# A change to a kernel

A Trainium2 kernel in raw Bass. Each change is traced through the code before it is run; then its result is given, and at the end why.

## The inputs

From the reference program:

~~~python
kernel_name = 'mk_gnn_preln_d4_gnn_r16_d17c29'
~~~

The reference program's inputs, by name, type and shape:

~~~text
x: float32 [6250, 256]
src: int32 [106250]
dst: int32 [106250]
edge_type_8: int32 [106250]
L0_gnn_Wq: float32 [256, 256]
L0_gnn_bq: float32 [256]
L0_gnn_Wk: float32 [256, 256]
L0_gnn_bk: float32 [256]
L0_gnn_Wv: float32 [256, 256]
L0_gnn_bv: float32 [256]
L1_gnn_W_in: float32 [256, 256]
L1_gnn_b_in: float32 [256]
L1_gnn_W_out: float32 [256, 256]
L1_gnn_b_out: float32 [256]
L1_gnn_W_ih: float32 [768, 512]
L1_gnn_b_ih: float32 [768]
L1_gnn_W_hh: float32 [768, 256]
L1_gnn_b_hh: float32 [768]
L2_gnn_weight: float32 [8, 256, 256]
L2_gnn_sl_w: float32 [256, 256]
L2_gnn_sl_b: float32 [256]
L3_gnn_W: float32 [256, 256]
L3_gnn_att_src: float32 [8, 32]
L3_gnn_att_dst: float32 [8, 32]
L3_gnn_bias: float32 [256]
L3_gnn_gamma: float32 [256]
L3_gnn_beta: float32 [256]
~~~

## The kernel

This version passes the check below. Parts that the changes do not touch are left out, as marked.

~~~python
from contextlib import ExitStack
import numpy as np
import concourse.bass as bass
from concourse import mybir
F32, I32, U8, BF16 = mybir.dt.float32, mybir.dt.int32, mybir.dt.uint8, mybir.dt.bfloat16
ALU, ACT, AX = mybir.AluOpType, mybir.ActivationFunctionType, mybir.AxisListType
DVE = mybir.EngineType.DVE
PE = mybir.EngineType.PE
P = 128
N, D, HEADS, DH, RELS, EDGES = 6250, 256, 8, 32, 8, 106250
TILES = 50
NP = TILES * P
COLS = 16 * -(-EDGES // (16 * P))
SLOTS = 880
GROUP = 8
RING = 16
HELD = 3 * GROUP
ITERS = SLOTS // RING
ACCW = D + HEADS
KHW = D + 1
SUMW = ACCW + HEADS
# ... lines 22 to 27 left out
assert P * COLS + (TILES - 1) * (P - 1) < (SLOTS + 1) * P and SLOTS % RING == 0 and 3 * SLOTS % HELD == 0
# ... lines 29 to 45 left out
    def wait(self, n=None):
# ... lines 47 to 53 left out
def build(nc, ctx, a, out):
    def sb(name, shape, dt=F32):
        return ctx.enter_context(nc.sbuf_tensor(name, shape, dt))
    def sem(name):
        return ctx.enter_context(nc.semaphore(name))
    def dram(name, shape, dt=F32):
        return nc.dram_tensor(name, shape, dt).ap()
# ... lines 61 to 66 left out
    def tile_rows(table, t, width=None):
        return table[bass.ds(t * P, P), :] if width is None else table[bass.ds(t * P, P), 0:width]
# ... lines 69 to 79 left out
    rows = sb("rows", [P, RING, ROW])
    oh = sb("oh", [P, 2, GROUP, P])
# ... lines 82 to 106 left out
    psum = ctx.enter_context(nc.psum_tensor("psum", [P, 8, 512], F32))
    stage = sem("stage")
    ring = [sem(f"ring{b}") for b in range(RING)]
# ... lines 110 to 168 left out
    def const_sync(sp):
        for to, name in ((u_dst, "dst"), (u_src, "src"), (u_typ, "typ")):
            sp.dma_start(to, a[name].rearrange("p c -> (p c)").rearrange("(r k) -> r k", k=KEYS)).then_inc(loaded, 16)
# ... lines 172 to 175 left out
    def const_gpsimd(pool):
        g = nc.gpsimd
        for b in range(RING):
            pool.dma_start(oh[:, 0, b, 0:8] if b < GROUP else oh[:, 1, b - GROUP, 0:8],
# ... lines 180 to 191 left out
        for b in range(RING):
# ... lines 193 to 212 left out
    def merge(c, to, of, d, flip=False, hi=None):
        v = nc.vector
        lo, hi = blocks(of, d)[:, :, 0], blocks(of, d)[:, :, 1] if hi is None else hi
        to_lo, to_hi = blocks(to, d)[:, :, 0], blocks(to, d)[:, :, 1]
# ... lines 217 to 339 left out
    def reload_sync(sp):
        sp.wait_ge(flags_set, 1)
        for to, of in ((breaks_on, on16), (breaks_back, back16)):
            sp.dma_start(to.rearrange("(g s) e -> g s e", s=GROUP), of).then_inc(flags_out, 16)
# ... lines 344 to 410 left out
    def carve(*shape, part=P, of=flat):
        size = int(np.prod(shape))
        at = place[0]
        place[0] += 2 * size
        assert place[0] <= of.shape[1]
# ... lines 416 to 429 left out
        def both(i, final=False):
# ... lines 431 to 475 left out
    def project(to, p, w, width, at, size, bias=None):
        for k in range(2):
            mm = nc.tensor.matmul(to, ht[p][:, k * P:(k + 1) * P], w[:, k * width + at:k * width + at + size],
                                  start=k == 0, stop=bias is None and k == 1)
        if bias is not None:
            mm = nc.tensor.matmul(to, ones16, bias, start=False, stop=True)
        return mm
    def load_weights(sp, *pairs):
        for to, of in pairs:
            sp.dma_start(to, of).then_inc(weights_sem, 16)
# ... lines 486 to 490 left out
    def l0_sync(sp):
# ... lines 492 to 495 left out
        def store_hots(first, to):
            for g in range(first, to):
# ... lines 498 to 541 left out
            for g in made[1 if t + 1 < TILES else 0:]:
                hot(g)
            dve.wait_ge(proj_ps, now(t // 2, t % 2))
            nc.vector.tensor_copy(kh3[:, t:t + 1, 0:D].rearrange("p a f -> p (a f)"),
                                  psum[:, 4 + t % 2, 0:D]).then_inc(dve_evac, 1)
    def l0_scalar(act):
        def prepare(i, p):
            root(act, i, p)
            turned_relu(act, i, p)
        def step(i, p, ni, np_):
            if ni is not None:
                prepare(ni, np_)
            act.wait_ge(qv_ps, now(i, p))
            act.wait_ge(out_a[p], 16 * (i + 1))
            nc.scalar.mul(qv[p][:, 0:D], psum[:, 2 + p, 0:D], scale_q)
            nc.scalar.copy(heads_of(qv[p][:, D:]), by_head(psum[:, 2 + p, D:2 * D])).then_inc(a_ready, 1)
        for p in range(2):
            nc.scalar.copy(ends_of(qv[p][:, D:]), ones[:, 0:HEADS])
        prepare(0, 0)
        tile_loop(act, 0, step)
    def l0_tensor(pe):
        def step(i, p, ni, np_):
            pe.wait_ge(ht_ready, now(i, p))
            pe.wait_ge(a_ready, prev(i, p))
            project(psum[:, 2 + p, :], p, wts, W0, 0, 2 * D, brow[:, 0:2 * D]).then_inc(qv_ps, 1)
            if ni is not None:
                turn(pe, ni, np_)
            pe.wait_ge(dve_evac, prev(i, p))
            project(psum[:, 4 + p, 0:D], p, wts, W0, 2 * D, D, brow[:, 2 * D:3 * D]).then_inc(proj_ps, 1)
        pe.wait_ge(weights_sem, 16)
        turn(pe, 0, 0)
        tile_loop(pe, 0, step)
    HOTS = 6
    hot_made, hots_out = sem("hot_made"), [sem(f"hots_out{b}") for b in range(HOTS)]
    oht_flat = oht[:, :, :, :].rearrange("p h g e -> p (h g e)")
    hot_at = [oh[:, b // 2, 4 * (b % 2):4 * (b % 2) + 4].rearrange("p g e -> p (g e)") for b in range(4)]
    hot_buf = [ap.bitcast(BF16) for ap in (*hot_at, oht_flat[:, W0:W0 + 512], oht_flat[:, W0 + 512:W0 + 1024])]
    stage_of(sync=l0_sync, vector=l0_vector, scalar=l0_scalar, tensor=l0_tensor)
    oh_ready, agg_done, acc_done = sem("oh_ready"), sem("agg_done"), sem("acc_done")
    def gather(pool, j, b, table, width, index):
        pool.wait_ge(agg_done, prev(j, b, RING))
        nc.gpsimd.indirect_dma_start(rows[:, b, 0:width], None, table,
                                     bass.IndirectOffsetOnAxis(index, 0)).then_inc(ring[b], 16)
    more_ring = [sem(f"more_ring{b}") for b in range(HELD - RING)]
    AT_ONCE = 4
    def row_landed(m):
        use, b = divmod(m, HELD)
        return (ring[b], landed(ITERS + use)) if b < RING else (more_ring[b - RING], 16 * (use + 1))
    def held_rows(width):
        return flat[:, 0:HELD * width].rearrange("p (r w) -> p r w", w=width)
    def gather_ahead(pool, m, to, table, index):
        if m >= HELD and m % AT_ONCE == 0:
            pool.wait_ge(agg_done, RING + SLOTS + m - HELD + AT_ONCE)
        nc.gpsimd.indirect_dma_start(to, None, table,
                                     bass.IndirectOffsetOnAxis(index, 0)).then_inc(row_landed(m)[0], 16)
    def slot_tiles(engine, s0, count=RING, of=tile_i):
        _, tiles = nc.values_load_multi_w_load_instructions(
            of[0:1, bass.ds(s0, count)], engines=[engine], min_val=0, max_val=TILES - 1,
            skip_runtime_bounds_check_because="a minimum with TILES - 1 made them")
        return tiles
    def slot_places(engine, s0, count, of, start, each):
        _, places = nc.values_load_multi_w_load_instructions(
            of[0:1, bass.ds(s0, count)], engines=[engine], min_val=start, max_val=start + 4 * (TILES - 1) * each,
            skip_runtime_bounds_check_because="a minimum with TILES - 1 made the tiles that they are made of")
        return [p.with_bounds(min_val=start, max_val=start + 4 * (TILES - 1) * each, guaranteed_mod_val=start % 4,
                              out_of_modulus=4) - start for p in places]
    def acc_places(s0, count):
        return slot_places(DVE, s0, count, acc_at_i, ACC_AT, SUMW)
    def at_place(table, place, width):
        return table[:, :].bitcast(U8)[:, bass.ds(place, 4 * width)].bitcast(F32)
    def one_hots(dve, j, s0, h, to=oh, local=dl):
        if to is oh:
            dve.wait_ge(agg_done, prev(j, h * GROUP + GROUP - 1, RING))
        nc.vector.tensor_tensor(
            to[:, h], iota_row[:, :].unsqueeze(1).to_broadcast([P, GROUP, P]),
            local[:, bass.ds(s0 + h * GROUP, GROUP)].unsqueeze(2).to_broadcast([P, GROUP, P]),
            ALU.is_equal).then_inc(oh_ready, 1)
    def aggregate(pe, j, b, row, banks=(6, 7)):
        pe.wait_ge(acc_done, now(j, b - len(banks), RING))
        nc.tensor.matmul(psum[:, banks[b % len(banks)], 0:row.shape[1]], oh[:, b // GROUP, b % GROUP], row,
                         start=True, stop=True).then_inc(agg_done, 1)
    def accumulate(dve, j, b, place, width, banks=(6, 7), sums=acc):
        dve.wait_ge(agg_done, now(j, b, RING))
        dve.wait_ge(acc_done, now(j, b - 1, RING))
        to = at_place(sums, place, width)
        nc.vector.tensor_tensor(to, to, psum[:, banks[b % len(banks)], 0:width], ALU.add).then_inc(acc_done, 1)
    oht_ps, oht_sb, wide_ready = sem("oht_ps"), sem("oht_sb"), sem("wide_ready")
    inherit_ready = sem("inherit_ready")
    key_ps, pair_used = sem("key_ps"), sem("pair_used")
    score_ready, score_ps = sem("score_ready"), sem("score_ps")
    alpha_ready = sem("alpha_ready")
    weight_ready, msg_ready, mark_ready = sem("weight_ready"), sem("msg_ready"), sem("mark_ready")
    row_ps, bound_ps, diff_ps, fall_ps = sem("row_ps"), sem("bound_ps"), sem("diff_ps"), sem("fall_ps")
    within_ready, bound_ready, across_ready = sem("within_ready"), sem("bound_ready"), sem("across_ready")
    begun, group_in = sem("begun"), [sem(f"group_in{h}") for h in range(2)]
    GH = GROUP * HEADS
    def keep_warm(bank, count):
        busy = ident[:, :].bitcast(BF16).unsqueeze(1).to_broadcast([P, 2, 2 * P])
        for _ in range(count):
            nc.tensor.matmul(bank, ones[:, :].bitcast(BF16)[:, 0:P], busy, start=True, stop=True)
    def dot_attention():
        banks = (1, 5, 6, 7)
        groups = [(j, h) for j in range(ITERS) for h in range(2)]
        vat = D
        dot_at = [0]
        def place_of(size, part=P, count=2):
            at = dot_at[0]
            dot_at[0] += count * size
            assert dot_at[0] <= 4000
            return [wts[0:part, at + k * size:at + (k + 1) * size] for k in range(count)]
        LINK = 2 * GROUP
        oh16 = [b.bitcast(BF16).rearrange("p (g e) -> p g e", e=P) for b in place_of(GROUP * P // 2)]
        breaks16 = [b.bitcast(BF16) for b in place_of(P // 2 + 1)]
        padded = place_of(3 * GH)
        score = [b[:, GH:2 * GH] for b in padded]
        within, across = place_of(P), place_of(P)
        running = place_of(P, part=GH)
        link = place_of(HEADS * LINK + 1, part=1)
        onward, bound = place_of(HEADS * LINK, part=1), place_of(HEADS * LINK, part=1)
        first_link = place_of(1, part=1)
        inherited, alpha = place_of(HEADS, part=1), place_of(HEADS)
        ident16 = place_of(P // 2, count=1)[0].bitcast(BF16)
        flipped, paired = place_of(P, count=2)
        negated = place_of(GH, count=1)[0]
        ps_turn = psum[:, 0, :].bitcast(BF16)
        ps_pair = lambda q: psum[:, 2 + q % 2, :]
        ps_score = psum[:, 4, 0:P]
        ps_diff = psum[:, 4, P:P + GH]
        ps_row = psum[0:1, 4, 2 * P:3 * P]
        ps_bound, ps_fall = psum[0:GH, 4, 400:402], psum[:, 0, 0:HEADS]
        def by_link(ap):
            return ap.rearrange("p (h q) -> p h q", q=LINK)
        def at(g):
            return groups[g] if g < len(groups) else None
        def slot(j, h):
            return j * RING + h * GROUP
        def nth(j, h):
            return 2 * j + h + 1
        def group_rows(h):
            return rows[:, h * GROUP:(h + 1) * GROUP, :]
        def value_heads(h):
            return group_rows(h)[:, :, vat:vat + ACCW].rearrange("p s (h d) -> p s h d", d=HW)
        def on_gpsimd(pool):
            for j in range(ITERS):
                for b in range(RING):
                    s = j * RING + b
                    gather(pool, j, b, qv_tab, ROW, src_i[:, s:s + 1])
        def on_sync(sp):
            for j, h in groups:
                g = nth(j, h) - 1
                if j > 0:
                    sp.wait_ge(oht_ps, now(j - 1, h))
                    sp.wait_ge(wide_ready, nth(j - 1, h))
                sp.dma_start(oh16[h].rearrange("p g e -> p (g e)"),
                             hots[g * P:(g + 1) * P, :]).then_inc(group_in[h], 16)
                if j > 0:
                    sp.wait_ge(across_ready, nth(j - 1, h))
                for k, of in enumerate((breaks_on, breaks_back)):
                    sp.dma_start(breaks16[h][k * GH:(k + 1) * GH, 0:P], of[g * GROUP:(g + 1) * GROUP, :].unsqueeze(0)
                                 .to_broadcast([HEADS, GROUP, P])).then_inc(group_in[h], 16)
        def turn_hot(pe, j, h):
            pe.wait_ge(group_in[h], 48 * (j + 1))
            pe.wait_ge(oht_sb, now(j, h - 1))
            for b in range(GROUP):
# ... lines 706 to 721 left out
        def keep_busy(pe, j, h, q, count):
            pe.wait_ge(pair_used, now(j, 4 * h + q, 8))
            keep_warm(ps_pair(q), count)
# ... lines 725 to 736 left out
        def fall_of_node(pe, j, h):
            pe.wait_ge(wide_ready, nth(j, h))
            pe.wait_ge(oht_sb, min(now(j, h + 1), now(ITERS - 1, 1)))
            node = oh[0:1, h, 0]
            nc.tensor.matmul(ps_fall, node, by_link(bound[h])[:, :, 0], start=True, stop=False)
            nc.tensor.matmul(ps_fall, node, inherited[h], start=False, stop=True).then_inc(fall_ps, 1)
        def sums_of(pe, j, h, slots):
            pe.wait_ge(wide_ready, nth(j, h))
            for s in slots:
                if s % 2 == 0:
                    pe.wait_ge(msg_ready, now(j, 4 * h + s // 2, 8))
                aggregate(pe, j, h * GROUP + s, rows[:, h * GROUP + s, vat:vat + ACCW], banks)
# ... lines 749 to 794 left out
        def widen(act, j, h):
            act.wait_ge(group_in[h], 48 * (j + 1))
            act.wait_ge(agg_done, prev(j, h * GROUP + GROUP - 1, RING))
            nc.scalar.copy(oh[:, h].rearrange("p g e -> p (g e)"),
# ... lines 799 to 873 left out
        def lower_sums(dve, c, j, h, place):
            dve.wait_ge(alpha_ready, now(j, h))
            dve.wait_ge(acc_done, now(j, h * GROUP - 1, RING))
# ... lines 877 to 885 left out
        def add(dve, j, h, s, places):
            accumulate(dve, j, h * GROUP + s, places[s], ACCW, banks)
# ... lines 888 to 902 left out
        def on_vector(dve):
# ... lines 904 to 946 left out
            dve.wait_ge(acc_done, now(ITERS - 1, RING - 1, RING))
        stage_of(sync=on_sync, gpsimd=on_gpsimd, tensor=on_tensor, scalar=on_scalar, vector=on_vector)
    edge_ps, top_ps = sem("edge_ps"), sem("top_ps")
    def edge_attention():
        THIRDS = HELD // GROUP
        groups = range(SLOTS // GROUP)
        banks = (1, 3, 5, 6, 7)
        before, slots_before = len(groups), 4 * SLOTS
        edge_at = [0]
        def place_of(size, part=P, count=2):
            at = edge_at[0]
            edge_at[0] += count * size
            assert edge_at[0] <= wts.shape[1]
# ... lines 960 to 988 left out
        def summed(n):
            return RING + slots_before + n + 1
# ... lines 991 to 1055 left out
        def fall_of_node(pe, g):
            pe.wait_ge(wide_ready, nth(g))
            pe.wait_ge(oht_sb, done(min(g + 1, groups[-1])))
            node = oh[0:1, g % 2, 0]
# ... lines 1060 to 1068 left out
        def sums_of(pe, g, slots):
            pe.wait_ge(wide_ready, nth(g))
            for s in slots:
# ... lines 1072 to 1074 left out
                pe.wait_ge(acc_done, summed(n - len(banks)))
                nc.tensor.matmul(psum[:, banks[n % len(banks)], 0:SUMW], oh[:, g % 2, s], held(n),
                                 start=True, stop=True).then_inc(agg_done, 1)
        def keep_busy(count):
            keep_warm(psum[:, 2, :], count)
# ... lines 1080 to 1123 left out
        def widen(act, g):
# ... lines 1125 to 1127 left out
            nc.scalar.copy(oh[:, g % 2].rearrange("p g e -> p (g e)"),
# ... lines 1129 to 1201 left out
        def lower_sums(dve, c, g, place):
            dve.wait_ge(alpha_ready, done(g))
            dve.wait_ge(acc_done, summed(g * GROUP - 1))
# ... lines 1205 to 1214 left out
        def add(dve, g, s, places):
            n = g * GROUP + s
            dve.wait_ge(agg_done, summed(n))
            dve.wait_ge(acc_done, summed(n - 1))
            to = at_place(acc, places[s], SUMW)
            nc.vector.tensor_tensor(to, to, psum[:, banks[n % len(banks)], 0:SUMW], ALU.add).then_inc(acc_done, 1)
# ... lines 1221 to 1235 left out
        def on_vector(dve):
# ... lines 1237 to 1243 left out
            for g in groups:
                more = g + 1 in groups
                if g % 2 == 0:
                    places = acc_places(g * GROUP, RING)
# ... lines 1248 to 1271 left out
            dve.wait_ge(acc_done, summed(SLOTS - 1))
# ... lines 1273 to 1275 left out
    x1b = [row for _ in range(2) for row in carve(D)]
    x1_out = hots_out[0:4]
    def uses_of(k, before, buffers=4):
# ... lines 1279 to 1531 left out
            yield "turn", (2 * m + 1, at)
            for _ in range(3):
                yield None
            dve.wait_ge(upper_kept, n + 2)
            merge(c, keys[1 - at], ps_cols(1), KEYS // 2, hi=upper(1, KEYS // 2))
            at = 1 - at
            for d in (1 << b for b in reversed(range(FIRST_K - 1))):
                yield None
                merge(c, keys[1 - at], keys[at], d)
                at = 1 - at
        assert at == SORTED
        dve.sem_inc(cols_ready, 1)
        yield "slots", 0
        for _ in range(3):
            yield None
        dve.wait_ge(slots_turned, 2)
        c.then(v.tensor_copy(slot_f.rearrange("p (g s) -> p g s", s=GROUP), by_slot(0)))
        yield None
        c.step(v.tensor_scalar(out_src_i, slot_i, (1 << NODE_BIT) - 1, None, ALU.bitwise_and))
        c.step(v.tensor_scalar(tile1_s, slot_i, TILE_BIT, None, ALU.logical_shift_right))
        yield None
        c.then(v.tensor_scalar(local_i, slot_i, NODE_BIT, 255, ALU.logical_shift_right, ALU.bitwise_and))
        c.step(v.tensor_copy(out_dl, local_i))
        c.then(v.tensor_scalar(out_at_i, tile1_s[64:65, :], -1.0, float(TILES - 1), ALU.add, ALU.min))
        c.then(v.tensor_scalar(out_at_i, out_at_i, 4.0 * KHW, float(KH_AT), ALU.mult, ALU.add))
        yield None
        for k in range(5):
            c.step(v.memset(kh3[:, 10 * k:10 * (k + 1), :], 0.0))
            yield None
        c.wait()
        dve.sem_inc(by_source, 1)
    part_tab = dram("part_tab", [NP, 4 * D])
    l1_rows = held_rows(KHW + 3)
    spare = flat[:, HELD * (KHW + 3):HELD * (KHW + 3) + 8 * D].rearrange("p (c f) -> p c f", f=D)
    g_h = wts[:, 0:D]
    g_turned = [spare[:, 2 * p:2 * p + 2] for p in range(2)]
    g_part = [spare[:, 4:8], parts[:, :].rearrange("p (c f) -> p c f", f=D)]
    marks6 = small[:, 28:40].rearrange("p (q c) -> p q c", q=2)
    g_max = small[:, 40:42]
    marks_row = [wts[0:6, 2272 + 64 * p:2272 + 64 * (p + 1)].bitcast(BF16) for p in range(2)]
    h_in, part_out = [sem("h_in0"), sem("h_in1")], [sem("part_out0"), sem("part_out1")]
    half_ready, half_ps, half_sb = sem("half_ready"), sem("half_ps"), sem("half_sb")
    part_ps, part_sb = sem("part_ps"), sem("part_sb")
    EACH = SLOTS // TILES
    W2 = RELS * D + D
    w2_rows, b2_rows = acc[:, 0:2 * W2], acc[:, 2 * W2 + 2 * RELS * D:2 * W2 + 2 * RELS * D + D]
    hwb = [acc[:, 2 * W2 + p * RELS * D:2 * W2 + (p + 1) * RELS * D] for p in range(2)]
    xsb = [acc[:, 2 * W2 + 2 * RELS * D + (1 + p) * D:2 * W2 + 2 * RELS * D + (2 + p) * D] for p in range(2)]
    att_in = sem("att_in")
    def l1_sync(sp):
        for to, name in ((u_src, "src"), (u_dst, "dst")):
            sp.dma_start(to, a[name].rearrange("p c -> (p c)").rearrange("(r k) -> r k", k=KEYS)).then_inc(ends_in, 16)
        sp.wait_ge(pads_ready, 2)
        sp.dma_start(keys_i[0][EROWS:P, :], pads.rearrange("r b j -> r (b j)")).then_inc(pads_in, 16)
        sp.wait_ge(pads_in, 32)
        def load(t):
            if t > 0:
                sp.wait_ge(half_ps, t)
            sp.dma_start(g_h, tile_rows(h1_tab, t)).then_inc(h_in[t % 2], 16)
        sp.wait_ge(by_source, 1)
        load(0)
        for t in range(TILES):
            if t + 1 < TILES:
                load(t + 1)
            sp.wait_ge(part_sb, t + 1)
            sp.dma_start(tile_rows(part_tab, t).rearrange("p (c f) -> p c f", f=D), g_part[t % 2]).then_inc(
                part_out[t % 2], 16)
        load_weights(sp, (w2_rows.rearrange("p (k n) -> p k n", k=2), kmajor(a["w2"], 2)),
                     (b2_rows, a["b2"].to_broadcast([P, D])))
        for p in range(2):
            sp.wait_ge(part_out[p], 16 * TI)
    def l1_gpsimd(pool):
        pool.wait_ge(ones_set, 1)
        for n in range(2 * SLOTS):
            s = n % SLOTS
            if n == SLOTS:
# ... lines 1608 to 1614 stand in the diff
            if t >= TILES:
                return
            p, total = t % 2, acc3[:, t:t + 1, 0:KHW].rearrange("p a f -> p (a f)")
            if phase == 0:
                if t >= 2:
                    dve.wait_ge(half_ps, t - 1)
                c.step(v.tensor_scalar_min(marks6[:, p, 3:6], total[:, D:].to_broadcast([P, 3]), 1.0))
                c.step(v.tensor_scalar_max(g_max[:, p:p + 1], total[:, D:], 1.0))
            if phase == 1:
                c.wait()
                c.step(v.reciprocal(rdeg[:, t:t + 1], g_max[:, p:p + 1]))
            if phase == 2:
                c.wait()
                v.tensor_scalar(total[:, 0:D], total[:, 0:D], rdeg[:, t:t + 1], None, ALU.mult).then_inc(half_ready, 1)
        v.memset(l1_rows[:, :, D:KHW], 1.0).then_inc(ones_set, 1)
        c.step(v.memset(marks6, 1.0))
        one_hots(dve, K1, 0, 0)
        one_hots(dve, K1, 0, 1)
        c.then(v.memset(acc[:, :], 0.0))
        sorting = sort_by_source(dve, c)
        for n in range(2 * SLOTS):
            j, b, s = K1 + n // RING, n % RING, n % SLOTS
            if b == 0:
                places = acc_places(s, RING) if n < SLOTS else slot_places(DVE, s, RING, out_at_i, KH_AT, KHW)
            accumulate(dve, j, b, places[b], KHW, *((IN_BANKS, acc) if n < SLOTS else (OUT_BANKS, kh)))
            after = n + GROUP
            if n % GROUP == 2 and n > GROUP and after < 2 * SLOTS:
                one_hots(dve, K1 + after // RING, after % SLOTS // RING * RING, after % RING // GROUP,
                         local=dl if after < SLOTS else out_dl)
            if n % 3 == 1 and n < SLOTS:
                due[n] = next(sorting, None)
            if n >= SLOTS:
                halve(*divmod(n - SLOTS, EACH))
        assert next(sorting, "end") == "end"
        dve.wait_ge(acc_done, now(K1 + 2 * ITERS - 1, RING - 1, RING))
    def l1_scalar(act):
        for m in range(PHASES):
            for half, d in enumerate((1 << m, KEYS // 2)):
                act.wait_ge(cols_turned, 2 * PHASES + 2 * m + half + 1)
                nc.scalar.copy(upper(half, d), blocks(ps_cols(half), d)[:, :, 1]).then_inc(upper_kept, 1)
        for k in range(TILES):
            p = k % 2
            act.wait_ge(half_ps, k + 1)
            nc.scalar.copy(g_turned[p], psum[:, 0, :].rearrange("p (c f) -> p c f", f=D))
            nc.scalar.copy(marks_row[p], psum[0:6, 1, 0:P]).then_inc(half_sb, 1)
            act.wait_ge(part_ps, k + 1)
            if k >= 2:
                act.wait_ge(part_out[p], 16 * (k // 2))
            nc.scalar.copy(g_part[p][:, 0:2], psum[:, 2, :].rearrange("p (c f) -> p c f", f=D))
            nc.scalar.copy(g_part[p][:, 2:4], psum[:, 3, :].rearrange("p (c f) -> p c f", f=D)).then_inc(part_sb, 1)
    def l1_tensor(pe):
        t = nc.tensor
        def gates_of(k, phase):
            p = k % 2
            turned = [g_turned[p][:, b // 2, b % 2 * P:(b % 2 + 1) * P] for b in range(4)]
            weight = [folded[:, 0], folded[:, 1], w_hh[:, 0], w_hh[:, 1]]
            if phase == 4:
                pe.wait_ge(half_ready, k + 1)
                pe.wait_ge(h_in[p], 16 * (k // 2 + 1))
                pe.wait_ge(half_sb, k)
                for b in range(2):
                    t.transpose(psum[:, 0, b * P:(b + 1) * P], acc3[:, k, b * P:(b + 1) * P], ident[:, :])
            elif phase == 5:
                for b in range(2):
                    t.transpose(psum[:, 0, D + b * P:D + (b + 1) * P], g_h[:, b * P:(b + 1) * P], ident[:, :])
                t.matmul(psum[0:6, 1, 0:P], marks6[:, p], ident[:, :], start=True, stop=True).then_inc(half_ps, 1)
            elif 8 <= phase < 12:
                if phase == 8:
                    pe.wait_ge(half_sb, k + 1)
                    pe.wait_ge(part_sb, k)
                b = phase - 8
                t.matmul(psum[:, 2, :], turned[b], weight[b][:, 0:2 * D], start=b == 0, stop=False)
            elif phase == 12:
                t.matmul(psum[:, 2, :], marks_row[p], gb_in[:, 0:2 * D], start=False, stop=True)
                t.matmul(psum[:, 3, 0:D], turned[0], weight[0][:, 2 * D:], start=True, stop=False)
            elif phase == 13:
                t.matmul(psum[:, 3, 0:D], turned[1], weight[1][:, 2 * D:], start=False, stop=False)
                t.matmul(psum[:, 3, 0:D], marks_row[p], gb_in[:, 2 * D:3 * D], start=False, stop=True)
            elif phase == 14:
                t.matmul(psum[:, 3, D:], turned[2], weight[2][:, 2 * D:], start=True, stop=False)
                t.matmul(psum[:, 3, D:], turned[3], weight[3][:, 2 * D:], start=False, stop=False)
                t.matmul(psum[:, 3, D:], marks_row[p], gb_in[:, 3 * D:], start=False, stop=True).then_inc(part_ps, 1)
            else:
                return False
            return True
        def count(n):
            pe.wait_ge(mask_ready, TILES - 1 + n + 1)
            for b in range(PBLK):
                mm = t.matmul(psum[:, 4, n:n + 1], mask[n % MASKS][:, b * P:(b + 1) * P], one_b[0:EROWS],
                              start=b == 0, stop=b == PBLK - 1)
            mm.then_inc(mask_used, 1)
        def count_pads():
            pe.wait_ge(cnt_ready, 2)
            by_row = tcount.rearrange("p (r b) -> p r b", b=PBLK)
            for b in range(PBLK):
                mm = t.matmul(psum[0:PROWS, 4, 64 + b:64 + b + 1], by_row[:, :, b], ones[:, 0:1], start=True, stop=True)
            mm.then_inc(pads_ps, 1)
        def turn_keys(n, at):
            pe.wait_ge(cols_ready, 2 * PHASES + n + 1)
            for b in range(PBLK):
                mm = t.transpose(ps_cols(n % 2)[:, b * P:(b + 1) * P], keys[at][:, b * P:(b + 1) * P], ident[:, :])
            mm.then_inc(cols_turned, 1)
        def turn_slots():
            pe.wait_ge(cols_ready, 4 * PHASES + 1)
            for s in range(GROUP):
                mm = t.transpose(psum[:, s // 4, (s % 4) * P:(s % 4 + 1) * P], sorted_f[:, s * P:(s + 1) * P], ident[:, :])
            mm.then_inc(slots_turned, 1)
        pe.wait_ge(ones_set, 1)
        for n in range(2 * SLOTS):
            j, b = K1 + n // RING, n % RING
            if n % GROUP == 0:
# ... lines 1726 to 1733 stand in the diff
            if what == "pads":
                count_pads()
            if what == "turn":
                turn_keys(*at)
            if what == "slots":
                turn_slots()
    stage_of(sync=l1_sync, gpsimd=l1_gpsimd, vector=l1_vector, scalar=l1_scalar, tensor=l1_tensor)
    place[0] = common_end
    gx = xb
    gh, gpart, gout, gturned, gpre, gnew, gcand = (carve(n) for n in (D, 4 * D, D, D, 2 * D, D, D))
    cmax, cinv, marks3 = (carve(n) for n in (1, 1, 3))
    marks3_row = [m[0:3] for m in marks_row]
    CHUNKS = [(0, 512), (512, 512), (1024, 512), (1536, 512), (2048, 256)]
    ON_ACT = 3
    g_in, old_in = ([sem(f"{n}{p}") for p in range(2)] for n in ("g_in", "old_in"))
    pre_ready, base_ready, gt_ps, gt_sb, gate_ps = (
        sem(n) for n in ("pre_ready", "base_ready", "gt_ps", "gt_sb", "gate_ps"))
    gate_sum, new_sum, gate_sb, new_ready, cand_ready, step_ready = (
        sem(n) for n in ("gate_sum", "new_sum", "gate_sb", "new_ready", "cand_ready", "step_ready"))
    x2_ready, xs_ready, chunk_ps, chunk_act = (sem(n) for n in ("x2_ready", "xs_ready", "chunk_ps", "chunk_act"))
    ps_out, ps_marks, ps_norm = psum[:, 0, 0:D], psum[0:3, 0, D:D + P], psum[:, 0, 0:D]
    ps_gate, ps_new = psum[:, 1, :], psum[:, 2, 0:D]
    def mix_sync(sp):
        def load(t):
            i, p = at_tile(t)
            if t >= 2:
                sp.wait_ge(step_ready, t - 1)
                sp.wait_ge(base_ready, t - 1)
            sp.dma_start(gpart[p], tile_rows(part_tab, t)).then_inc(g_in[p], 16)
            sp.dma_start(gh[p], tile_rows(h1_tab, t)).then_inc(old_in[p], 16)
            if t >= 2:
                sp.wait_ge(xs_ready, t - 1)
                sp.wait_ge(norm_ready, prev(i, p))
            sp.dma_start(gx[p], tile_rows(x1_tab, t)).then_inc(x_in[p], 16)
        load(0)
        load(1)
        for t in range(TILES):
            i, p = at_tile(t)
            if t + 2 < TILES:
                load(t + 2)
            sp.wait_ge(chunk_act, ON_ACT * (t + 1))
            sp.wait_ge(a_ready, now(i, p))
            sp.dma_start(hw_tab[t * P * RELS:(t + 1) * P * RELS, :].rearrange("(n r) f -> n (r f)", r=RELS),
                         hwb[p]).then_inc(out_a[p], 16)
            sp.wait_ge(b_ready, now(i, p))
            sp.dma_start(tile_rows(xs_tab, t), xsb[p]).then_inc(out_b[p], 16)
        for p in range(2):
            sp.wait_ge(out_a[p], 16 * (2 * TI + 1))
            sp.wait_ge(out_b[p], 16 * (2 * TI + 1))
    def mix_gpsimd(pool):
        g = nc.gpsimd
        def base(t):
            i, p = at_tile(t)
            pool.wait_ge(old_in[p], 16 * (t // 2 + 1))
            pool.wait_ge(x_in[p], 16 * (i + 2))
            g.tensor_tensor(gx[p], gx[p], gh[p], ALU.add).then_inc(base_ready, 1)
        pool.wait_ge(weights_sem, 16 + 32)
        base(0)
        for t in range(TILES):
            i, p = at_tile(t)
            if t + 1 < TILES:
                base(t + 1)
            pool.wait_ge(base_ready, t + 1)
            pool.wait_ge(step_ready, t + 1)
            g.tensor_tensor(gx[p], gx[p], gcand[p], ALU.add).then_inc(x2_ready, 1)
            pool.wait_ge(x2_ready, t + 1)
            pool.wait_ge(out_b[p], 16 * (i - TI + 1))
            g.tensor_tensor(xsb[p], gx[p], b2_rows, ALU.add).then_inc(xs_ready, 1)
    def mix_vector(dve):
        v, c = nc.vector, v_own.bind(dve)
        def prepare(t):
            p, other = t % 2, kh3[:, t:t + 1, :].rearrange("p a f -> p (a f)")
            if t >= 2:
                dve.wait_ge(gt_ps, t - 1)
            c.step(v.tensor_scalar_min(marks3[p], other[:, D:KHW].to_broadcast([P, 3]), 1.0))
            c.then(v.tensor_scalar_max(cmax[p], other[:, D:KHW], 1.0))
# ... lines 1810 to 1876 left out
    def mix_tensor(pe):
# ... lines 1878 to 1889 left out
        def gates(t, to, at, size, freed):
# ... lines 1891 to 1894 left out
            for k in range(2):
                t_.matmul(to, gturned[p][:, k * P:(k + 1) * P], folded[:, 2 + k, at:at + size],
                          start=k == 0, stop=False)
            t_.matmul(to, marks3_row[p], gb_out[:, at:at + size], start=False, stop=True).then_inc(gate_ps, 1)
        def turn_norm(t):
            i, p = at_tile(t)
            pe.wait_ge(norm_ready, now(i, p))
            pe.wait_ge(gt_sb, min(t + 2, TILES))
            for k in range(2):
                mm = t_.transpose(ps_norm[:, k * P:(k + 1) * P], nb[p][:, k * P:(k + 1) * P], ident[:, :])
            mm.then_inc(turn_ps, 1)
        turn_out(0)
        gates(0, ps_gate, 0, 2 * D, gate_sum)
        gates(0, ps_new, 2 * D, D, new_sum)
        turn_out(1)
        pe.wait_ge(weights_sem, 16 + 32)
        for t in range(TILES):
            i, p = at_tile(t)
            if t + 1 < TILES:
                gates(t + 1, ps_gate, 0, 2 * D, gate_sum)
            turn_norm(t)
            if t + 1 < TILES:
                gates(t + 1, ps_new, 2 * D, D, new_sum)
            if t + 2 < TILES:
                turn_out(t + 2)
            pe.wait_ge(ht_ready, now(i - TI, p))
            for k, (at, size) in enumerate(CHUNKS):
                if t >= 1:
                    if k < ON_ACT:
                        pe.wait_ge(chunk_act, ON_ACT * (t - 1) + k + 1)
                    elif k == ON_ACT:
                        pe.wait_ge(a_ready, now(*at_tile(t - 1)))
                    else:
                        pe.wait_ge(b_ready, now(*at_tile(t - 1)))
                project(psum[:, 3 + k, 0:size], p, w2_rows, W2, at, size).then_inc(chunk_ps, 1)
    stage_of(sync=mix_sync, gpsimd=mix_gpsimd, vector=mix_vector, scalar=mix_scalar, tensor=mix_tensor)
    K2 = 3 * ITERS
    l2_rows = held_rows(SUMW)
    W3 = D + 2 * HEADS
    w3_rows = wts[:, 0:2 * W3]
    w3_wide = w3_rows.rearrange("p (k n) -> p k n", k=2)
    att_both = bcast[:, 0:2 * D].rearrange("p (a f) -> p a f", a=2)
    folding = [wts[:, 2 * W3 + k * 2 * D:2 * W3 + (k + 1) * 2 * D].rearrange("p (a f) -> p a f", a=2) for k in range(2)]
    def l2_sync(sp):
        load_weights(sp, (w3_wide[:, :, 0:D], kmajor(a["w3"], 2)))
        sp.dma_start(bcast, a["rows3"].to_broadcast([P, 5 * D])).then_inc(att_in, 16)
    def l2_gpsimd(pool):
        for n in range(SLOTS):
            m = 2 * SLOTS + n
            gather_ahead(pool, m, l2_rows[:, m % HELD, 0:D], hw_tab, rel_i[:, n:n + 1])
    def l2_vector(dve):
        c = v_own.bind(dve)
        one_hots(dve, K2, 0, 0)
        one_hots(dve, K2, 0, 1)
        c.then(nc.vector.memset(acc[:, :], 0.0))
        def fold_scores(k):
            w = w3_wide[:, k, 0:D].unsqueeze(1).to_broadcast([P, 2, D])
            c.then(nc.vector.tensor_tensor(folding[k], w, att_both, ALU.mult))
            c.step(nc.vector.tensor_reduce(w3_wide[:, k, D:].rearrange("p (a h) -> p a h", a=2),
                                           folding[k].rearrange("p a (h d) -> p a h d", d=DH), axis=AX.X, op=ALU.add))
        for n in range(SLOTS):
            j, b = K2 + n // RING, n % RING
            if b == 0:
                places = acc_places(n, RING)
            accumulate(dve, j, b, places[b], D, REL_BANKS)
            if n == 2 * RING + 4:
                dve.wait_ge(att_in, 16)
                dve.wait_ge(weights_sem, 16 + 32 + 16)
                fold_scores(0)
            if n == 2 * RING + 12:
                fold_scores(1)
            after = n + GROUP
            if n % GROUP == 2 and n > GROUP and after < SLOTS:
                one_hots(dve, K2 + after // RING, after // RING * RING, after % RING // GROUP)
        dve.wait_ge(acc_done, now(K2 + ITERS - 1, RING - 1, RING))
    def l2_tensor(pe):
        for n in range(SLOTS):
            j, b = K2 + n // RING, n % RING
            if n % GROUP == 0:
                pe.wait_ge(oh_ready, 2 * (j - K1) + b // GROUP + 1)
# ... lines 1975 to 1981 stand in the diff
    xs_in, x3_out, xh_out = (*x_in, *h_in), (*out_b, *part_out), (*out_a, *hots_out[4:6])
    x_used = sem("x_used")
    def xs_landed(t):
        return 16 * ((3 * TI + 1 if t % 4 < 2 else TI) + t // 4 + 1)
    def x3_stored(t):
        return 16 * ((2 * TI + 1 if t % 4 < 2 else TI) + t // 4 + 1)
    def xh_stored(t):
        return 16 * ((2 * TI + 1 if t % 4 < 2 else uses_of(t % 4 + 2, GROUPS, HOTS)) + t // 4 + 1)
    pairs = kh[:, 3072:3072 + TILES * 2 * HEADS].rearrange("p (t a h) -> p t a h", a=2, h=HEADS)
    def l3_sync(sp):
        def load(t):
            if t >= 4:
                sp.wait_ge(x_used, t - 3)
            sp.dma_start(xs4[t % 4], tile_rows(xs_tab, t)).then_inc(xs_in[t % 4], 16)
        def store_rows(t):
            sp.wait_ge(act_evac, now(t // 2, t % 2))
            sp.dma_start(tile_rows(xh_tab, t), xr[t % 4]).then_inc(xh_out[t % 4], 16)
        for t in range(3):
            load(t)
        for t in range(TILES):
            if t + 3 < TILES:
                load(t + 3)
            sp.wait_ge(a_ready, now(*at_tile(t, 3)))
            sp.dma_start(tile_rows(x3_tab, t), x3b[t % 4]).then_inc(x3_out[t % 4], 16)
            if t >= 1:
                store_rows(t - 1)
        store_rows(TILES - 1)
        for t in range(TILES - 4, TILES):
            sp.wait_ge(x3_out[t % 4], x3_stored(t))
            sp.wait_ge(xh_out[t % 4], xh_stored(t))
    def l3_vector(dve):
        v, c = nc.vector, v_own.bind(dve)
        def sums(t):
            dve.wait_ge(xs_in[t % 4], xs_landed(t))
            if t >= 4:
                dve.wait_ge(x3_out[t % 4], x3_stored(t - 4))
            v.scalar_tensor_tensor(x3b[t % 4], acc3[:, t:t + 1, 0:D].rearrange("p a f -> p (a f)"), rdeg[:, t:t + 1],
                                   xs4[t % 4], ALU.mult, ALU.add).then_inc(x_used, 1)
        spread, gather_stats, variance, inverse, normal = norm_steps(dve, c, x3b, 3)
        def residual(t):
            i, p = at_tile(t, 3)
            dve.wait_ge(norm_ready, now(i, p))
            v.scalar_tensor_tensor(x3b[t % 4], nb[p], 0.0, x3b[t % 4], ALU.max, ALU.add).then_inc(a_ready, 1)
        sums(0)
        dve.wait_ge(x_used, 1)
        variance(0, gather_stats(0, spread(0)))
        for t in range(TILES):
            more = t + 1 < TILES
            if more:
                sums(t + 1)
            n = inverse(t)
            if more:
                dve.wait_ge(x_used, t + 2)
                after_n = spread(t + 1)
            normal(t, n)
            if more:
                after_n = gather_stats(t + 1, after_n)
                variance(t + 1, after_n)
            residual(t)
        dve.wait_ge(act_evac, now(*at_tile(TILES - 1, 0)))
        c.step(v.tensor_scalar(adst_at_i, tile_i, 4.0 * ADSTW, float(ADST_AT), ALU.mult, ALU.add))
        c.step(v.tensor_copy(adst_parts[:, :, 0], pairs[:, :, 1]))
        c.then(v.tensor_tensor(own3, pairs[:, :, 0], pairs[:, :, 1], ALU.add))
        c.step(v.scalar_tensor_tensor(own, own, 0.2, own, ALU.mult, ALU.max))
        for k in range(2):
            c.then(v.tensor_tensor(adst_parts[:, :, k + 1], adst_parts[:, :, k], adst_cut[:, :, k], ALU.subtract))
    def l3_scalar(act):
        def evacuate(t):
            i, p = at_tile(t, 3)
            act.wait_ge(proj_ps, now(i - 2 * TI, p))
            if t >= 4:
                act.wait_ge(xh_out[t % 4], xh_stored(t - 4))
            nc.scalar.copy(heads_of(xr[t % 4]), by_head(psum[:, 2 + p, 0:D]))
            nc.scalar.copy(ends_of(xr[t % 4]), psum[:, 2 + p, D:D + HEADS])
            nc.scalar.copy(pairs[:, t], psum[:, 2 + p, D:D + 2 * HEADS].rearrange(
                "p (a h) -> p a h", h=HEADS)).then_inc(act_evac, 1)
# ... lines 2058 to 2080 left out
    NT, FXH, FX, SQ = FULL + 1, 4, 4, 4
# ... lines 2082 to 2110 left out
    def final_vector(dve):
# ... lines 2112 to 2165 left out
        def scale(t):
            row = fx[t % FX][0:count_of(t)]
            c.step(v.tensor_tensor(total_of(t), total_of(t), by_head(gain_b[0:count_of(t)]), ALU.mult))
            dve.wait_ge(f_in[t % FX], x_landed(t))
            return c.step(v.tensor_tensor(row, row, lift_b[0:count_of(t)], ALU.add))
        n = scale(0)
        for t in range(NT):
# ... lines 2173 to 2176 left out
            row = by_head(fx[t % FX][0:count_of(t)])
            v.tensor_tensor(row, row, total_of(t), ALU.add).then_inc(f_ready, 1)
# ... lines 2179 to 2234 left out
    def start_vector(dve):
        give(dve, 2, var_ready, norm_ready, dve_evac, a_ready, b_ready, score_ready)
        give(dve, 8, pair_used, msg_ready)
        give(dve, RING, acc_done)
# ... lines 2239 to 2241 left out
    def start_tensor(pe):
# ... lines 2243 to 2245 left out
        give(pe, RING, agg_done)
# ... lines 2247 to 2272 left out
def kernel(**inputs):
# ... lines 2274 to 2282 left out
    row = lambda *names: np.concatenate([g[n].reshape(-1) for n in names])[None]
    arrays = {
        "x": x, "src": edges("src", N), "dst": edges("dst", N), "typ": edges("edge_type_8", 0),
        "w0": np.concatenate([g["L0_gnn_Wq"], g["L0_gnn_Wv"], g["L0_gnn_Wk"]], 1),
        "b0": row("L0_gnn_bq", "L0_gnn_bv", "L0_gnn_bk"),
        "w_in": g["L1_gnn_W_in"].T, "w_out": g["L1_gnn_W_out"].T,
        "w_ih": g["L1_gnn_W_ih"].T, "w_hh": g["L1_gnn_W_hh"].T,
        "b1": row("L1_gnn_b_in", "L1_gnn_b_out", "L1_gnn_b_ih", "L1_gnn_b_hh"),
        "w2": np.concatenate([*g["L2_gnn_weight"], g["L2_gnn_sl_w"].T], 1), "b2": row("L2_gnn_sl_b"),
        "w3": g["L3_gnn_W"],
        "rows3": row("L3_gnn_att_src", "L3_gnn_att_dst", "L3_gnn_bias", "L3_gnn_gamma", "L3_gnn_beta"),
# ... lines 2294 to 2296 left out
    args = {k[3:]: nc.dram_tensor(k, v.shape, mybir.dt.from_np(v.dtype), kind="ExternalInput").ap()
# ... lines 2298 to 2302 left out
~~~

## The check

Each version is built for the chip and then run in the instruction-level simulator with its race detector on. The run must end, and the outputs must be finite and agree with the reference within bounds. A version can fail by a data race, a semaphore race, a deadlock, NaN or inf, wrong values, a read of memory that it has not written, or a refusal by the build. The simulator fills memory that was never written with NaN and refuses most reads of bytes that still belong to an earlier tile.

## Change 1, to the kernel above

~~~diff
--- before.py
+++ after.py
@@ -1608,7 +1608,7 @@
                 pool.wait_ge(by_source, 1)
             index = src_i if n < SLOTS else out_src_i
             gather_ahead(pool, n, l1_rows[:, n % HELD, 0:D], h1_tab, index[:, s:s + 1])
-    IN_BANKS, OUT_BANKS, REL_BANKS = (6, 7), (6, 7), (4, 5, 6, 7)
+    IN_BANKS, OUT_BANKS, REL_BANKS = (5, 6, 7), (5, 6, 7), (4, 5, 6, 7)
     def l1_vector(dve):
         v, c = nc.vector, v_own.bind(dve)
         def halve(t, phase):
@@ -1726,8 +1726,8 @@
                 pe.wait_ge(oh_ready, 2 * (j - K1) + b // GROUP + 1)
             pe.wait_ge(*row_landed(n))
             aggregate(pe, j, b, l1_rows[:, n % HELD, 0:KHW], IN_BANKS if n < SLOTS else OUT_BANKS)
-            if n < SLOTS or (n - SLOTS) // EACH >= TILES or not gates_of(*divmod(n - SLOTS, EACH)):
-                keep_warm(psum[:, 5, :], 3)
+            if n >= SLOTS and (n - SLOTS) // EACH < TILES:
+                gates_of(*divmod(n - SLOTS, EACH))
             what, at = due.get(n - 1) or (None, None)
             if what == "count":
                 count(at)
@@ -1975,7 +1975,6 @@
             m = 2 * SLOTS + n
             pe.wait_ge(*row_landed(m))
             aggregate(pe, j, b, l2_rows[:, m % HELD, 0:D], REL_BANKS)
-            keep_warm(psum[:, 0, :], 3)
     stage_of(sync=l2_sync, gpsimd=l2_gpsimd, vector=l2_vector, tensor=l2_tensor)
     place[0] = common_end
     xs4, x3b, xr = ([row for _ in range(2) for row in carve(n)] for n in (D, D, ACCW))
~~~

### Trace

1. The diff, in order.
- `IN_BANKS` and `OUT_BANKS` go from `(6, 7)` to `(5, 6, 7)`. This affects `aggregate` (TensorE write), its `acc_done` threshold, and `accumulate` (VectorE read) for n = 0..1759.
- In `l1_tensor` the `keep_warm(psum[:, 5, :], 3)` fillers go, and `gates_of` is called under a new condition.
- In `l2_tensor` the `keep_warm(psum[:, 0, :], 3)` filler goes.

2. Is `gates_of` called at the same n? Formerly the `or` chain reached it only when `n >= SLOTS` and `(n - SLOTS) // EACH < TILES`. The new guard is exactly that. EACH = 880 // 50 = 17, so n = 880..1729 reach it both ways. Its return value is now ignored, which only chose the filler. Equal.

3. Did a removed filler carry a wait or increment? `keep_warm` contains only `nc.tensor.matmul(...)` with no `then_inc` and no `wait_ge`. Nothing counted is lost. The filler write to bank 5 is gone, so it cannot overwrite the new sums there. Closed.

4. Other users of bank 5 in layer 1: the gates write banks 0, 1, 2 and 3; `count` and `count_pads` use bank 4; `turn_slots` uses banks 0 and 1. The definition of `ps_cols` is left out, so its banks are not judged. The old filler wrote all of bank 5 throughout the n < SLOTS half, which contains the key turns, so live sort data there would already have been destroyed.

5. Bank choice by hand. Both sides use `banks[b % len(banks)]` with `b = n % RING`, RING = 16.
- n = 0,1,2,3: banks 5,6,7,5.
- n = 12,13,14,15: banks 5,6,7,5.
- n = 16,17,18: b = 0,1,2, banks 5,6,7.
Slots 15 and 16 therefore both use bank 5. Sixteen is a multiple of 2 and of 4, but not of 3. Writer and reader of one n still agree on its bank, so the question is only reuse.

6. What guards reuse? `pe.wait_ge(acc_done, now(j, b - len(banks), RING))` waits for accumulation n - 3.
- n = 3, bank 5: last user 0, waits for 0. Good.
- n = 15: last user 12, waits for 12. Good.
- n = 16: last user 15, waits for 13 only. Accumulation 15 is not covered.
- n = 17, bank 6: last user 13, waits for 14. Good.
- n = 18, bank 7: last user 14, waits for 15. Good.
The seam at each b = 0 is exposed. A middle one is n = 880 against 879 (b = 15); the last is n = 1744 against 1743.

7. Could another wait before matmul 16 imply accumulation 15?
- `oh_ready`: for group n = 16 the one-hots are made after `accumulate` of n = 10 (`after` = 18). That VectorE instruction precedes accumulation 15, so it proves nothing.
- `row_landed(16)`: the gathers wait only on `agg_done` in `gather_ahead`, and at m = 16 not even that, since m < HELD.
- Sort work: TensorE consumes `due.get(n - 1)` after aggregate n. Before matmul 16 that is `due[14]`, and entries exist only for n % 3 == 1, so the newest is `due[13]`. Even at other seams the newest possible is for n - 2.
- Gates: phase 4 waits `half_ready, k + 1`, incremented at phase 2 of the same tile, also earlier than accumulation n - 1. `half_sb` and `part_sb` come from ScalarE.
None closes it.

8. Does TensorE's own order or `agg_done` help? Accumulation 15 waits for `agg_done` of 15, then reads `psum[:, 5, 0:257]`. Matmul 16, with `start=True`, writes the same 257 columns and may begin once accumulation 13 is done. The engines run separately. The Trainium skill's PSUM page says a TensorE write beside a VectorE read in one bank and quadrant is a collision that the hardware does not arbitrate. Here the bytes are also identical, so an early write would replace sum 15 by sum 16.

9. Is there deadlock? Waiting on n - 3 is looser than on n - 2, and the VectorE chain is unchanged, so there is no cycle. The operand shape of 257 fp32 fits one 512-column bank.

10. Layer 2 keeps four banks: n = 15 uses bank 7, n = 16 bank 4, and 16 waits for 12, the previous user of bank 4. Removing its filler is harmless.

11. Weighing: the only fault is the ring seam, present 109 times, first at slot 16. It is a missing order on every run. With the race detector on, the forecast is a PSUM race between matmul 16 and accumulation 15 on bank 5.

Verdict before the run: it fails with a data race (chance of passing: 3 in 100).

### Result

The version failed with a data race.

~~~text
PsumBankConflict: PSUM bank conflict (core 0): DVE READ(psum) and the earlier PE WRITE(psum) both use PSUM bank 5, partitions 0-31, and nothing orders them: the earlier instruction is PE instruction #5717 and engine DVE is only synchronized with PE instructions through #5716.
Prior Instruction I-74321 :  PE Matmult wait:S[acc_done]>=910 out=[dt.float32@psum_set+2560:[[4096, 128], [1, 257]]] in=[dt.float32@rows_set+4160:[[8320, 128], [1, 257]], dt.float32@oh_set:[[2048, 128], [1, 128]]] start_tensor_calc=True stop_tensor_calc=True tile_size=(128, 128) tile_position=(0, 0)  update:S[agg_done]++1
Current Instruction I-31257 : DVE TensorTensor wait:S[acc_done]>=911 out=[dt.float32@acc_set:R[DVE_tmp_load_shared_31180][[13600, 128], [1, 257]]] in=[dt.float32@acc_set:R[DVE_tmp_load_shared_31180][[13600, 128], [1, 257]], dt.float32@psum_set+2560:[[4096, 128], [1, 257]]] op=AluOpType.add  update:S[acc_done]++1
~~~

## Trying a fix

Step 6 found it: the `PE Matmult` waiting for `acc_done` 910 is matmul 16; the `DVE TensorTensor` waiting for 911 is accumulation 15, still reading bank 5. Both sides must rotate banks by the running slot, so three banks continue across `RING` seams and the existing wait suffices.

~~~diff
--- before.py
+++ after.py
@@ -619,5 +619,5 @@
     def aggregate(pe, j, b, row, banks=(6, 7)):
         pe.wait_ge(acc_done, now(j, b - len(banks), RING))
-        nc.tensor.matmul(psum[:, banks[b % len(banks)], 0:row.shape[1]], oh[:, b // GROUP, b % GROUP], row,
+        nc.tensor.matmul(psum[:, banks[(j * RING + b) % len(banks)], 0:row.shape[1]], oh[:, b // GROUP, b % GROUP], row,
                          start=True, stop=True).then_inc(agg_done, 1)
     def accumulate(dve, j, b, place, width, banks=(6, 7), sums=acc):
@@ -625,5 +625,5 @@
         dve.wait_ge(acc_done, now(j, b - 1, RING))
         to = at_place(sums, place, width)
-        nc.vector.tensor_tensor(to, to, psum[:, banks[b % len(banks)], 0:width], ALU.add).then_inc(acc_done, 1)
+        nc.vector.tensor_tensor(to, to, psum[:, banks[(j * RING + b) % len(banks)], 0:width], ALU.add).then_inc(acc_done, 1)
     oht_ps, oht_sb, wide_ready = sem("oht_ps"), sem("oht_sb"), sem("wide_ready")
     inherit_ready = sem("inherit_ready")
~~~

Each bank now returns after exactly three slots, as the `acc_done` threshold assumes. Tuples of two or four keep their choice, because 16 is a multiple of both. Layer 1 may start on another bank than before, but `ones_set` follows the last accumulation of layer 0 on VectorE. The remaining risk is a left-out use of bank 5, likely none, since the old filler overwrote it. A pass is expected. Chance of passing: 91 in 100.

The patched version passed the check.

The message puts the write of matmul 16 before the read of accumulation 15. The pass confirms that a continuous slot index on both sides closes the seams in the simulator; the patched version was not run on a chip. Rotating by the running slot is one cure and not the only one: a wait of matmul n for accumulation n - 1 at each `b == 0` would order the seam too. It cures the fault without an added wait: three banks and the removed fillers stay, and no overlap is given up. The printed four-bank callers keep their assignment; the two-bank default would too, but no printed call uses it after change 1. That no left-out line of layer 1 uses bank 5 was a guess of the forecast, and the run raised no clash there.

## Why change 1 failed

The deciding rule is the code's own wait distance: a wait for slot n - 3 proves reuse only if each bank recurs no sooner than every third slot. An index that restarts every `RING` slots keeps that promise only when the tuple's length divides 16. The old two-bank rotation was safe because 2 divides 16. The PSUM page says that the hardware does not arbitrate such a collision, so a chip could get an error or wrong sums too.

The trace in hindsight. The forecast was right. Steps 5 and 6 decided it, and both hold: the bank table and the wait that stops at accumulation 13. Step 7 rightly ruled out `oh_ready`, `due` and the gates as hidden ordering. The seam count recounts to 109, from n = 16 to n = 1744. Step 4 left the banks of `ps_cols` open because its definition is left out; the patched version still uses bank 5 and passed, so the simulator found no clash there.

To carry over. When a buffer ring's length changes and its index restarts at an outer period, check that the length divides that period or that another wait orders the seam; otherwise the wait "n minus length" misses the last reader at each seam.
